# A change to a kernel

A Trainium2 kernel in raw Bass. Each change is traced through the code before it is run; then its result is given, and at the end why.

## The inputs

From the reference program:

~~~python
kernel_name = 'mk_recurrent_d1_jaxref_r4_5720d6'
~~~

The reference program's inputs, by name, type and shape:

~~~text
L0_attn_x: float32 [2, 2048, 256]
L0_attn_Ws: float32 [16, 256]
L0_attn_bs: float32 [16]
L0_attn_Wi: float32 [16, 256]
L0_attn_bi: float32 [16]
L0_attn_Wo: float32 [256, 16]
L0_attn_bo: float32 [256]
L0_attn_Wg: float32 [256, 256]
L0_attn_bg: float32 [256]
L0_attn_ln_w: float32 [256]
L0_attn_ln_b: float32 [256]
L0_attn_A: float32 [16, 16]
L0_ffn_input_ids: int32 [2, 128]
L0_ffn_gate_w: float32 [16, 256]
L0_ffn_gate_b: float32 [16]
L0_ffn_w13: float32 [16, 256, 256]
L0_ffn_w2: float32 [16, 256, 128]
L0_ffn_w13_s: float32 [256, 256]
L0_ffn_w2_s: float32 [256, 128]
~~~

## The kernel

This version passes the check below. Parts that the changes do not touch are left out, as marked.

~~~python
import concourse.bass as bass
from concourse import mybir
from contextlib import ExitStack
import numpy as np
PHASE_TILES = (12, 8, 12)
GROUP_TILES = (4, 4, 4, 8, 4, 4, 4)
EXPERTS, CHOICES, TILES = 16, 4, 32
FULL_FIRST = PHASE_TILES[0] * CHOICES - EXPERTS + 1
FULL_SECOND = (PHASE_TILES[0] + PHASE_TILES[1]) * CHOICES - 2 * EXPERTS + 1
MAIN_PAGES = TILES * CHOICES
PAGES = MAIN_PAGES + EXPERTS
def recurrent_gated_moe(nc: bass.Bass, x, w13t, w2t, router_wt, router_b, gate_wt, gate_b_row, state_wt, input_wt,
                        state_b, input_b, rec_at, out_wt, out_b_row, ln_w, ln_b, out, x_slots, y_slots,
                        h_states):
    f32, f16, bf16, i32, u32 = (mybir.dt.float32, mybir.dt.float16, mybir.dt.bfloat16, mybir.dt.int32,
                                mybir.dt.uint32)
    ALU, ACT, AX = mybir.AluOpType, mybir.ActivationFunctionType, mybir.AxisListType
    P = 128
    T, D = x.shape
    KD = D // P
    NT = T // P
    E = router_wt.shape[2]
    N = rec_at.shape[0]
    F = w2t.shape[0]
# ... lines 25 to 27 left out
    BT = 4
    NB = NT // BT
# ... lines 30 to 43 left out
    PAIRS = [*range(E, E + OPEN_AT, 2), *range(0, E, 2), *range(E + OPEN_AT, PAGES, 2)]
    NPAIR = len(PAIRS)
# ... lines 46 to 60 left out
    WG, W2 = KD * 2 * F, D
# ... lines 62 to 65 left out
    SLOTS = 3
# ... lines 67 to 72 left out
    STEPS = (WARM, L)
    VL = 8
    ROOT_GUESS, ROOT_STEPS = float(0x5F3759DF), 3
# ... lines 76 to 81 stand in the diff
    FIN_RING = 3
    XF_RING = 2
    XM_RING = 2
# ... lines 85 to 88 left out
    HEAD_FIRST = [sum(6 if a in TURN_AT else 4 for a in range(b)) for b in range(NB + 1)]
    PER_HEAD_STEP, PER_HALF_SCATTER, PER_HALF_GATHER = 1.4, 1.65, 1.3
    HEAD_FREE = 3
    HEAD_SCATTERS = HEAD_FREE + int(HEAD_FIRST[NB] * PER_HEAD_STEP)
    SCATTER_HALF, GATHER_HALF = 5, 74
    ctx = ExitStack()
    with ctx:
        def sb(name, shape, dt=f32):
            return ctx.enter_context(nc.sbuf_tensor(name, shape, dt))
        def sem(name):
            return ctx.enter_context(nc.semaphore(name))
        w_all = sb("w_all", [P, E, WE], f16)
        w_shared = sb("w_shared", [P, WE], f16)
        mix_sb = sb("mix_sb", [P, NT, D])
        sh_hT = sb("sh_hT", [P, 2, T], f16)
        xn_parts = sb("xn_parts", [P, XN_RING, BT, 2, D], f16)
# ... lines 105 to 109 left out
        H_rows = x_flat[:, 0:T // 2].bitcast(f16)
# ... lines 111 to 113 left out
        H_p = x_flat[:, r_at + 3 * BW:r_at + 4 * BW].bitcast(f16).rearrange("p (i c j) -> p i c j", i=2, j=L)
        u_tok = x_flat[:, r_at + BW:r_at + 2 * BW].rearrange("p (i g n) -> p i g n", i=BT, g=G)
        x_m = x_flat[:, r_at:r_at + XM_RING * FT * D].rearrange("p (r n d) -> p r n d", r=XM_RING, n=FT)
        f_at = r_at + XM_RING * FT * D
        x_fin = x_flat[:, f_at:f_at + XF_RING * FT * D].rearrange("p (r n d) -> p r n d", r=XF_RING, n=FT)
# ... lines 119 to 125 stand in the diff
        xT_at = [mix_sb[:, (b + 1) * BT:(b + 2) * BT, :].rearrange("p n d -> p (n d)") for b in range(NB - 1)]
        xT_at.append(y_ring[:, :, :, :].rearrange("p r b d -> p (r b d)")[:, 0:BT * D])
# ... lines 128 to 138 stand in the diff
            at[0] += width
            assert at[0] <= 6 * D
            v = v if dt is f32 else v.bitcast(dt)
            return v.rearrange(pattern, **dims) if pattern else v
        gate_f = scratch_of(KD * D, "p (k d) -> p k d", k=KD)
        state_f = scratch_of(2 * KD * N, "p (i k n) -> p i k n", i=2, k=KD)
        state_rep = scratch_of(KD * G * N, "p (k g n) -> p k g n", k=KD, g=G)
        state_sum = scratch_of(KD * N, "p (k n) -> p k n", k=KD)
        state_w = scratch_of(KD * N, "p (k n) -> p k n", k=KD)
        lnb_rep = scratch_of(KD * P, "p (k m) -> p k m", k=KD)
# ... lines 149 to 156 left out
        ident_f, ident_h = sb("ident_f", [P, P]), sb("ident_h", [P, P], f16)
        shift_f = sb("shift_f", [P, P])
        before_h, ones_h = sb("before_h", [P, P], f16), sb("ones_h", [P, P], f16)
        ones_col = sb("ones_col", [P, 1])
        zero_h = sb("zero_h", [P, 2 * D], f16)
        zero_e = sb("zero_e", [P, E])
        lnw_sb, lnb_sb = sb("lnw_sb", [P, KD]), sb("lnb_sb", [P, KD])
        router_f, rs_p = sb("router_f", [P, KD, E]), sb("rs_p", [P, 2, KD, RS], f16)
        router_bias = sb("router_bias", [P, E])
        gate_p = sb("gate_p", [P, 2, KD, D], f16)
# ... lines 167 to 170 left out
        bias_part = sb("bias_part", [1, 3, D], f16)
        outw_f, outw_c, outw_rows = sb("outw_f", [P, D]), sb("outw_c", [P, D], f16), sb("outw_rows", [P, D], f16)
# ... lines 173 to 179 left out
        idx_h = sb("idx_h", [P, GT, TOPK], f16)
        iota_e, open_row = sb("iota_e", [P, E], f16), sb("open_row", [P, E])
        place = sb("place", [P, 2])
        chosen = sb("chosen", [P, NT, TOPK, E], f16)
        chosen_2 = sb("chosen_2", [P, GT, 2, E], f16)
        chosen_any = sb("chosen_any", [P, NT, E], f16)
# ... lines 186 to 197 left out
        passed_h = sb("passed_h", [P, 1], f16)
# ... lines 199 to 205 left out
        bank = [ctx.enter_context(nc.psum_tensor(f"bank{i}", [P, 512], f32)) for i in range(8)]
        TP, ROUTE, SG, SU, GATE = [bank[0], bank[1]], [bank[2], bank[6]], bank[4], bank[5], bank[7]
        GATES = [GATE, bank[3]]
        RANK_BANK = [bank[3], bank[1], bank[7]]
# ... lines 210 to 216 stand in the diff
        ys_view = y_slots.rearrange("(b p) d -> p b d", p=P)
        def routed(n, part, tiles=1):
# ... lines 219 to 221 left out
        SCAN = bank[6]
# ... lines 223 to 245 left out
        x_slotted = [sem(f"x_slotted{b}") for b in range(NB)]
        xb_in = [sem(f"x_block_in{i}") for i in range(XB_RING)]
        y_out = [sem(f"y_out{i}") for i in range(YS_RING)]
# ... lines 249 to 258 left out
        x_lo, xT_lo, choose_step, any_done, page_step, slot_step = (
            sem("x_lo"), sem("xT_lo"), sem("choose_step"), sem("any_done"), sem("page_step"), sem("slot_step"))
        slots_made, passed_step, passed_int, experts_step = (sem("slots_made"), sem("passed_step"), sem("passed_int"),
                                                             sem("experts_step"))
        w_lo, sh_hidden, sh_lo, gate_pre = sem("w_lo"), sem("sh_hidden"), sem("sh_lo"), sem("gate_pre")
# ... lines 264 to 267 left out
        u_scaled, scan_carry, flag_step, h_lo_state = (sem("u_scaled"), sem("scan_carry"), sem("flag_step"),
                                                       sem("h_lo_state"))
        q_low_done = sem("q_low_done")
        pair_hidden, pair_lo, pair_hT = sem("pair_hidden"), sem("pair_lo"), sem("pair_hT")
        mix_gated, mix_done, combined, product, summed = (sem("mix_gated"), sem("mix_done"), sem("combined"),
                                                          sem("product"), sem("summed"))
# ... lines 274 to 287 stand in the diff
            eng.wait_ge(s, 1)
            eng.sem_inc(s, -1)
# ... lines 290 to 298 left out
        UNIT_PAIR = tuple(40 + 10 * c // 3 for c in range(10))
# ... lines 300 to 305 left out
        UNIT_SLOT = {SLOTS * p: c for c, p in enumerate(UNIT_PAIR)}
        MIX_SLOT = {93 + 6 * c: c for c in range(NU)}
        def mix_place(slot, offset):
            return MIX_SLOT.get(slot - offset)
# ... lines 310 to 313 left out
                    return p, at_ // 3 * 2 + at_ % 3
            return None
# ... lines 316 to 322 stand in the diff
            return [(k, j) for j in range(FT) for k in range(TOPK)]
        def xb_at(n):
            return (n + XB_SHIFT) % XB_RING
        def under(n):
            first, width = xb_at(n) * PW // 2, PW // 2
            stages = range(first // WH, (first + width - 1) // WH + 1)
            return [max(w for w in range(E + 1) if w % STAGES == i) for i in stages]
        def y_landed(n):
            return 16 * (n // YS_RING + 1)
        block = ctx.enter_context(nc.Block())
        @block.sync
        def _(eng):
# ... lines 335 to 344 left out
            def fill(s, first, end):
                rows = x_slots[first * P:end * P, :].rearrange("(p b) w -> p b w", p=P)
# ... lines 347 to 360 left out
            for b in range(X_RING, NB):
# ... lines 362 to 371 left out
            def load_blocks(n):
                b = PAIRS[n]
# ... lines 374 to 380 stand in the diff
                if n == PHASE_PAIR[2]:
# ... lines 382 to 388 stand in the diff
                eng.dma_start(ys_view[:, b:b + 2, :], y_ring[:, n % YS_RING, :, :]).then_inc(y_out[n % YS_RING], 16)
            def load_x_again(c):
# ... lines 391 to 414 left out
            def beside(slot):
# ... lines 416 to 422 left out
                    load_x_again(c)
                if (c := unit_place(slot, STORE)) is not None:
# ... lines 425 to 433 stand in the diff
                beside(SLOTS * n + 1)
                beside(SLOTS * n + 2)
            store_y(NPAIR - 1)
            for c in range(len(UNIT_PAIR), NU):
# ... lines 438 to 446 left out
        def _(eng):
            for t in (zero_h[:, :], ident_h[:, :], ident_f[:, :], shift_f[:, :], rec_bd[:, :], zero_e[:, :]):
# ... lines 449 to 457 left out
            for j, (t, base) in enumerate(((ident_h, 0), (ident_f, 0), (shift_f, N))):
# ... lines 459 to 466 left out
            def head_step(i):
                b = max(b for b in range(NB) if HEAD_FIRST[b] <= i)
# ... lines 469 to 475 left out
                elif at_ == 1:
                    eng.wait_ge(sh_up_u, b + 1)
                elif at_ == 2:
                    eng.wait_ge(gate_mm, 2 * b + 1)
                elif at_ == 3 and b in TURN_AT:
                    eng.wait_ge(logits, TURN_AT[b] + 1)
# ... lines 482 to 491 stand in the diff
                elif i >= HEAD_SCATTERS:
                    half_pair(SCATTER_HALF + int((i - HEAD_SCATTERS) / PER_HALF_SCATTER))
            def beside_gather(i):
                h = GATHER_HALF + int(i / PER_HALF_GATHER)
                if h <= 2 * NPAIR:
                    half_pair(h)
            def slot_x(s):
                for n in range(TILE0[s], TILE0[s] + PHASE_TILES[s]):
# ... lines 500 to 504 left out
                    for k in range(TOPK):
                        beside_scatter(n * TOPK + k)
                        eng.indirect_dma_start(
                            out=x_slots,
# ... lines 509 to 511 left out
            def gather_y(c):
                r = c % FIN_RING
                if c == 0 or READY_PAIR[c] > READY_PAIR[c - 1]:
                    for n in range(READY_PAIR[c] - YS_RING, READY_PAIR[c]):
                        eng.wait_ge(y_out[n % YS_RING], y_landed(n))
                if c == 0:
                    for b in range(NB):
# ... lines 519 to 531 left out
            eng.wait_ge(x_normed, NB)
# ... lines 533 to 536 left out
        def _(eng):
            def transposed(s, src_of, n, signal):
                tb = TP[s][:, :].bitcast(f16)
                for j in range(n):
                    t = eng.transpose(tb[:, j * P:(j + 1) * P], src_of(j), ident_h[:, :])
                t.then_inc(signal, 1)
            def x_transpose_part(b, part):
                s, made, taken = b % XN_RING, (x_hi, x_lo)[part], (xT_hi, xT_lo)[part]
                eng.wait_ge(made, b + 1)
                if b == NB - 1 and part == 1:
# ... lines 547 to 554 left out
            def route_batch(b):
                order = [(pa, pw, k) for k in range(KD) for pa in range(2) for pw in range(2)]
                eng.wait_ge(xT_hi, b + 1)
                eng.wait_ge(xT_lo, b + 1)
                if b:
                    eng.wait_ge(scored, b)
# ... lines 561 to 567 left out
            def rank(g):
# ... lines 569 to 571 left out
                if g == SECOND_GROUP:
                    eng.wait_ge(xT_lo, NB - 1)
# ... lines 574 to 606 left out
            def bias_products():
# ... lines 608 to 615 left out
                for k in range(KD):
                    mm = eng.matmul(GATE[:, 0:D], lnb_rep[:, k, :], gate_f[:, k, :], start=k == 0, stop=k == KD - 1)
                mm.then_inc(gate_b_mm, 1)
            def gates(b, half):
                if b == 0 and half == 0:
                    eng.wait_ge(gate_w_step, KD + 2)
                    eng.wait_ge(gate_b_step, 2)
                    eng.wait_ge(state_b_step, 2)
                elif b == 0:
# ... lines 625 to 627 left out
                else:
                    eng.wait_ge(gate_pre, 2 * b - 1 + half)
                for i2 in range(2):
                    i = half * 2 + i2
                    steps = [(k, pz, pw) for k in range(KD) for pz, pw in SPLIT3]
# ... lines 633 to 636 left out
            def shared_up(b):
# ... lines 638 to 642 left out
                for half, bk, signal in ((0, SG, sh_up_g), (1, SU, sh_up_u)):
                    steps = [(k, px, pw) for k in range(KD) for px, pw in SPLIT3]
                    for j, (k, px, pw) in enumerate(steps):
                        at_w = pw * WH + (2 * k + half) * F
                        mm = eng.matmul(bk[:, :], w_shared[:, at_w:at_w + F], xT[b][:, px, k, :], start=j == 0,
# ... lines 648 to 653 left out
            eng.wait_ge(state_step, KD + 4)
# ... lines 655 to 664 left out
            for b in range(NB):
# ... lines 666 to 676 left out
                if b < NB - 1:
# ... lines 678 to 687 left out
                    expert_value[b0 + i] = v
            def weights_of(b, first, end):
# ... lines 690 to 711 stand in the diff
                        load_experts(b)
# ... lines 713 to 739 stand in the diff
            def u_transpose():
                eng.wait_ge(u_scaled, 2)
                eng.wait_ge(diagonal, 2)
                eng.wait_ge(gate_pre, 2 * NB)
# ... lines 744 to 780 left out
            def out_mix(c):
# ... lines 782 to 786 left out
                for j in range(FT):
                    n = c * FT + j
                    mm = eng.matmul(SP[0][:, j * D:(j + 1) * D], H_rows[0:HK, n * P:(n + 1) * P], outw_rows[0:HK, :],
                                    start=True, stop=True)
                mm.then_inc(mix_mm, 1)
            def shared_down(c):
                if c == 0:
# ... lines 794 to 796 left out
                    eng.wait_ge(sh_hi, NB)
                    eng.wait_ge(sh_lo, NB)
                else:
                    eng.wait_ge(combined, FT * (TOPK * (c - 1) + 1))
                for j in range(FT):
                    n = c * FT + j
                    for i, (ph, pw) in enumerate(SPLIT3):
                        mm = eng.matmul(SP[1][:, j * D:(j + 1) * D], sh_hT[:, ph, n * P:(n + 1) * P],
                                        w_shared[:, pw * WH + WG:pw * WH + WG + W2], start=i == 0, stop=i == 2)
                mm.then_inc(sh_down, 1)
            def beside(slot):
# ... lines 808 to 822 left out
                if (c := mix_place(slot, 0)) is not None:
                    out_mix(c)
# ... lines 825 to 847 stand in the diff
        def _(eng):
            def norm_stats(b):
# ... lines 850 to 886 left out
            def x_low(b):
                s = b % XN_RING
                eng.wait_ge(x_hi, b + 1)
                eng.tensor_tensor(xn_parts[:, s, :, 1, :], xn_f[:, b % 2, :, :], xn_parts[:, s, :, 0, :],
                                  ALU.subtract).then_inc(x_lo, 1)
            def x_transposed(b):
                eng.wait_ge(x_t, 2 * b + 2)
                eng.tensor_copy(xT[b][:, 1, :, :], TP[1][:, :].bitcast(f16).rearrange("p (k t) -> p k t", k=KD))\
                    .then_inc(xT_lo, 1)
            def choose_scores(g):
                nt, at_ = GROUP_TILES[g], GRP_STEPS[g]
                r = slice(GRP0[g], GRP0[g] + nt)
                eng.wait_ge(scored, (GRP0[g] + nt - 1) // BT + 1)
# ... lines 900 to 937 left out
            def pages_first():
# ... lines 939 to 952 left out
                eng.scalar_tensor_tensor(out=first_row[:, :], in0=end, scalar=float(P), in1=full_rows[:, :], op0=ALU.mult,
                                         op1=ALU.subtract).then_inc(page_step, 1)
            def room_first():
                eng.wait_ge(page_step, 7)
                eng.scalar_tensor_tensor(out=room[0][:, :], in0=full_rows[:, :], scalar=float(P), in1=count_cols(0),
                                         op0=ALU.add, op1=ALU.subtract).then_inc(page_step, 1)
                eng.wait_ge(page_step, 8)
                eng.scalar_tensor_tensor(out=row_at[0][:, :], in0=open_row[:, :], scalar=float(P), in1=room[0][:, :],
                                         op0=ALU.add, op1=ALU.subtract).then_inc(page_step, 1)
            def pages_second():
# ... lines 963 to 967 left out
                eng.tensor_tensor(over[:, :], count_cols(1), room[0][:, :], ALU.subtract).then_inc(page_step, 1)
# ... lines 969 to 976 left out
                eng.tensor_tensor(part[:, :], touched, full, ALU.subtract).then_inc(page_step, 1)
# ... lines 978 to 984 left out
                eng.tensor_tensor(start_1[:, :], end_full, full, ALU.subtract).then_inc(page_step, 1)
                eng.wait_ge(page_step, base + 10)
                eng.scalar_tensor_tensor(out=jump_1[:, :], in0=start_1[:, :], scalar=float(P), in1=room[0][:, :],
                                         op0=ALU.mult, op1=ALU.subtract).then_inc(page_step, 1)
                eng.tensor_tensor(jump_2[:, :], end_part, part[:, :], ALU.subtract).then_inc(page_step, 1)
                eng.wait_ge(page_step, base + 12)
                eng.tensor_tensor(jump_1[:, :], jump_1[:, :], row_at[0][:, :], ALU.subtract).then_inc(page_step, 1)
                eng.tensor_tensor(jump_2[:, :], jump_2[:, :], end_full, ALU.subtract).then_inc(page_step, 1)
                eng.wait_ge(page_step, base + 14)
                eng.tensor_scalar(jump_2[:, :], jump_2[:, :], float(P), None, ALU.mult).then_inc(page_step, 1)
            def room_second():
# ... lines 996 to 998 left out
                eng.scalar_tensor_tensor(out=room[1][:, :], in0=touched, scalar=float(P), in1=over[:, :], op0=ALU.mult,
                                         op1=ALU.subtract).then_inc(page_step, 1)
# ... lines 1001 to 1007 left out
            def pages_over(g):
# ... lines 1009 to 1011 left out
                eng.tensor_tensor(over[:, :], count_cols(i + 1), room[i][:, :], ALU.subtract).then_inc(page_step, 1)
# ... lines 1013 to 1018 left out
            def pages_placed(g):
# ... lines 1020 to 1025 left out
                eng.tensor_tensor(start_1[:, :], end, new, ALU.subtract).then_inc(page_step, 1)
                eng.wait_ge(page_step, base + 6)
                eng.scalar_tensor_tensor(out=jump_1[:, :], in0=start_1[:, :], scalar=float(P), in1=room[i][:, :],
                                         op0=ALU.mult, op1=ALU.subtract).then_inc(page_step, 1)
                eng.wait_ge(page_step, base + 7)
                eng.tensor_tensor(jump_1[:, :], jump_1[:, :], row_at[i][:, :], ALU.subtract).then_inc(page_step, 1)
            def room_left(g):
# ... lines 1033 to 1036 left out
                eng.scalar_tensor_tensor(out=room[i + 1][:, :], in0=new, scalar=float(P), in1=over[:, :], op0=ALU.mult,
                                         op1=ALU.subtract).then_inc(page_step, 1)
# ... lines 1039 to 1097 left out
            def weights_low(n):
# ... lines 1099 to 1101 left out
                eng.scalar_tensor_tensor(out=dst[:, WH:WE], in0=st, scalar=WS, in1=dst[:, 0:WH], op0=ALU.mult,
                                         op1=ALU.subtract).then_inc(w_lo, 1)
            def state_weights():
# ... lines 1105 to 1109 left out
                eng.tensor_copy(state_rep[:, :, :, :],
                                state_sum[:, :, None, :].to_broadcast([P, KD, G, N])).then_inc(state_step, 1)
# ... lines 1112 to 1114 left out
                eng.wait_ge(state_step, 2 + KD)
                eng.tensor_copy(rs_p[:, 0, :, E:RS], state_w[:, :, :]).then_inc(state_step, 1)
                eng.wait_ge(state_step, 3 + KD)
                eng.tensor_tensor(rs_p[:, 1, :, E:RS], state_w[:, :, :], rs_p[:, 0, :, E:RS],
                                  ALU.subtract).then_inc(state_step, 1)
            def gate_bias_rows():
                eng.wait_ge(lnb_in, 16)
                eng.tensor_copy(lnb_rep[:, :, :], lnb_sb[:, :, None].to_broadcast([P, KD, P])).then_inc(gate_b_step, 1)
            def gate_weights():
# ... lines 1124 to 1131 left out
                eng.wait_ge(gate_w_step, KD)
                eng.tensor_copy(gate_p[:, 0, :, :], gate_f[:, :, :]).then_inc(gate_w_step, 1)
                eng.wait_ge(gate_w_step, KD + 1)
                eng.tensor_tensor(gate_p[:, 1, :, :], gate_f[:, :, :], gate_p[:, 0, :, :], ALU.subtract).then_inc(gate_w_step, 1)
# ... lines 1136 to 1144 left out
            def out_bias():
                eng.wait_ge(ob_in, 16)
                eng.tensor_scalar(bias_f[:, :], bias_in[:, :], WS, None, ALU.mult).then_inc(out_b_step, 1)
                for j in range(3):
                    eng.wait_ge(out_b_step, 1 + 2 * j)
                    eng.tensor_copy(bias_part[:, j, :], bias_f[:, :]).then_inc(out_b_step, 1)
                    if j < 2:
                        eng.wait_ge(out_b_step, 2 + 2 * j)
                        eng.tensor_tensor(bias_f[:, :], bias_f[:, :], bias_part[:, j, :], ALU.subtract).then_inc(out_b_step, 1)
            def out_weights():
# ... lines 1155 to 1157 left out
                eng.scalar_tensor_tensor(out=outw_rows[2 * N:4 * N, :], in0=outw_f[2 * N:4 * N, :], scalar=WS,
                                         in1=outw_c[2 * N:4 * N, :], op0=ALU.mult, op1=ALU.subtract).then_inc(outw_step, 1)
                eng.tensor_copy(outw_rows[0:2 * N, :], outw_c[0:2 * N, :]).then_inc(outw_step, 1)
            def shared_hidden(b):
                eng.wait_ge(sh_up_u, b + 1)
                eng.wait_ge(sh_silu_done, b + 1)
                if b:
                    eng.wait_ge(sh_hi, b)
                    eng.wait_ge(sh_lo, b)
                eng.scalar_tensor_tensor(out=sh_h[:, :], in0=SU[:, :], scalar=DESCALE, in1=sh_silu[:, :],
                                         op0=ALU.mult, op1=ALU.mult).then_inc(sh_hidden, 1)
            def shared_low(b):
                eng.wait_ge(sh_hi, b + 1)
                eng.tensor_tensor(sh_hT[:, 1, b * BW:(b + 1) * BW], sh_h[:, :], sh_hT[:, 0, b * BW:(b + 1) * BW],
                                  ALU.subtract).then_inc(sh_lo, 1)
            def gates(b, half):
# ... lines 1174 to 1183 left out
                last.then_inc(gate_pre, 1)
            def u_ratio(h):
                eng.wait_ge(logits, NB // 2 * (h + 1))
                eng.wait_ge(x_normed, NB)
                eng.wait_ge(ratio_step, 3 * NG)
                g0, g1 = h * G // 2, (h + 1) * G // 2
                eng.tensor_tensor(u_tok[:, :, g0:g1, :].rearrange("p i g n -> p g i n"),
                                  routed(h * NHALF, 1, NHALF).rearrange("p (g i) n -> p g i n", i=BT),
                                  z_ratio[:, h * NHALF:(h + 1) * NHALF].rearrange("p (g i) -> p g i", i=BT)[:, :, :, None]
                                  .to_broadcast([P, G // 2, BT, N]), ALU.mult).then_inc(u_scaled, 1)
# ... lines 1194 to 1196 left out
            eng.scalar_tensor_tensor(out=rs_p[:, 1, :, 0:E], in0=router_f[:, :, :], scalar=WS,
                                     in1=rs_p[:, 0, :, 0:E], op0=ALU.mult, op1=ALU.subtract).then_inc(router_split, 1)
# ... lines 1199 to 1313 left out
            def state_parts():
                eng.wait_ge(h_hi_state, 1)
                eng.scalar_tensor_tensor(out=H_p[:, 1, :, :], in0=H[1][:, :, :], scalar=XS, in1=H_p[:, 0, :, :],
# ... lines 1317 to 1323 stand in the diff
                eng.scalar_tensor_tensor(out=h_sb[:, n % 2, 0:nb, :], in0=gv[:, 0:nb, F:2 * F], scalar=DESCALE,
                                         in1=silu_sb[:, n % 2, 0:nb, :], op0=ALU.mult, op1=ALU.mult).then_inc(pair_hidden, 1)
# ... lines 1326 to 1340 stand in the diff
                eng.tensor_scalar(x_m[:, r, 1, :], x_m[:, r, 1, :], rstd2[:, 0, n:n + 1], q_bias[:, n:n + 1], ALU.mult,
                                  ALU.add).then_inc(q_low_done, 1)
            def out_gate(c):
                tiles = mix_sb[:, c * FT:(c + 1) * FT, :].rearrange("p n d -> p (n d)")
                eng.wait_ge(mix_mm, c + 1)
                if c == 0:
                    eng.wait_ge(gate_done, 2 * NB)
                eng.scalar_tensor_tensor(out=tiles, in0=tiles, scalar=1.0, in1=SP[0][:, :], op0=ALU.add,
# ... lines 1349 to 1356 left out
            def combine(c, k):
# ... lines 1358 to 1362 left out
                for j in range(FT):
# ... lines 1364 to 1368 left out
                    eng.scalar_tensor_tensor(out=acc, in0=fin_y[:, r, j, k, :], scalar=topk_w[:, n, k:k + 1],
                                             in1=SP[1][:, j * D:(j + 1) * D] if k == 0 else acc, op0=ALU.mult,
                                             op1=ALU.add).then_inc(combined, 1)
            LAST = NU - 1
            def combine_last(j, k):
# ... lines 1374 to 1381 left out
                eng.scalar_tensor_tensor(out=acc, in0=fin_y[:, r, j, k, :], scalar=topk_w[:, n, k:k + 1],
                                         in1=acc if k else SP[1][:, j * D:(j + 1) * D], op0=ALU.mult,
# ... lines 1384 to 1404 left out
            def beside(slot):
# ... lines 1406 to 1455 left out
                if (c := unit_place(slot, PRODUCT)) is not None:
                    multiply(c)
# ... lines 1458 to 1464 stand in the diff
                if (step := scan_place(SLOTS * n + 1)) is not None:
                    scan_sum(*step)
                if n + 1 < NPAIR:
                    pair_up(n + 1)
# ... lines 1469 to 1476 stand in the diff
                    if in_tail(c, 1 + k):
                        combine(c, k)
# ... lines 1479 to 1496 left out
        def _(eng):
# ... lines 1498 to 1511 left out
            def x_norm_values(b):
                eng.wait_ge(scale_step, SCALE_STEPS * (b // 2 + 1))
                if b >= 2:
                    eng.wait_ge(x_lo, b - 1)
# ... lines 1516 to 1520 left out
            def x_high(b):
# ... lines 1522 to 1524 left out
                eng.activation(xn_parts[:, b % XN_RING, :, 0, :], xn_f[:, b % 2, :, :], ACT.Copy).then_inc(x_hi, 1)
# ... lines 1526 to 1528 left out
            def x_transposed(b):
                eng.wait_ge(x_t, 2 * b + 1)
                if b == NB - 3:
                    eng.wait_ge(state_step, KD + 4)
                    eng.wait_ge(state_b_step, 2)
                    eng.wait_ge(gate_w_step, KD + 2)
                    eng.wait_ge(gate_b_step, 3)
                eng.activation(xT[b][:, 0, :, :], TP[0][:, :].bitcast(f16).rearrange("p (k t) -> p k t", k=KD),
                               ACT.Copy).then_inc(xT_hi, 1)
            def x_low_transposed(b):
                eng.wait_ge(x_t, 2 * b + 2)
                eng.activation(xT[b][:, 1, :, :], TP[1][:, :].bitcast(f16).rearrange("p (k t) -> p k t", k=KD),
                               ACT.Copy).then_inc(xT_lo, 1)
            def route_batch(b):
                eng.wait_ge(logits, b + 1)
                eng.activation(scores[:, b * BT:(b + 1) * BT, :], routed(b * BT, 0, BT), ACT.Tanh,
                               scale=0.5 * DESCALE).then_inc(scored, 1)
            def weights_high(n):
# ... lines 1547 to 1549 left out
                eng.activation(dst[:, 0:WH], w_stage[:, i, :], ACT.Copy, scale=WS).then_inc(w_hi, 1)
            def shared_up(b):
# ... lines 1552 to 1554 left out
                eng.activation(sh_silu[:, :], SG[:, :], ACT.Silu, scale=DESCALE).then_inc(sh_silu_done, 1)
            def shared_hidden(b):
                eng.wait_ge(sh_hidden, b + 1)
                eng.activation(sh_hT[:, 0, b * BW:(b + 1) * BW], sh_h[:, :], ACT.Copy).then_inc(sh_hi, 1)
            def gates(b, half):
                n = b * BT + half * 2
                eng.wait_ge(gate_pre, 2 * b + half + 1)
# ... lines 1562 to 1576 left out
            for b in range(NB):
# ... lines 1578 to 1589 left out
                if b < NB - 1:
# ... lines 1591 to 1604 left out
            def general_recurrence():
                v = differs(eng)
                with eng.If(v != 0):
                    with eng.Fori(0, PASSES):
                        for j in range(L):
# ... lines 1610 to 1644 stand in the diff
                eng.wait_ge(xm_in[r], 16 * (c // XM_RING + 1))
                eng.activation(x_m[:, r, 0, :], x_m[:, r, 0, :], ACT.Identity, bias=q_bias[:, n:n + 1],
                               scale=rstd2[:, 0, n:n + 1]).then_inc(q_done, 1)
# ... lines 1648 to 1651 left out
            def beside(slot):
# ... lines 1653 to 1663 left out
                if slot == PARTS:
                    eng.wait_ge(flag_step, 3)
                    eng.activation(H_p[:, 0, :, :], H[1][:, :, :], ACT.Copy, scale=XS).then_inc(h_hi_state, 1)
                if (c := mix_place(slot, 0)) is not None:
                    quiet_x(c)
# ... lines 1669 to 1680 stand in the diff
                if n < NPAIR:
# ... lines 1682 to 1689 stand in the diff
            for j in range(FT):
                s = fin_sum[:, (NU - 1) % FIN_RING, j, :]
                eng.wait_ge(combined, TOPK * (FT * (NU - 1) + j + 1))
                eng.activation(s, s, ACT.Silu, scale=1.0 / WS).then_inc(silu_done, 1)
def kernel(**inputs):
# ... lines 1695 to 1697 left out
    P = 128
    B, S, D = a["L0_attn_x"].shape
# ... lines 1700 to 1703 left out
    n_e, gu, _ = w13.shape
    n = a["L0_attn_A"].shape[0]
    arrays = {
        "x": a["L0_attn_x"].reshape(B * S, D),
        "w13t": w13.reshape(n_e, gu, D // P, P).transpose(3, 0, 2, 1).reshape(P, n_e, (D // P) * gu),
# ... lines 1709 to 1727 left out
    x_slots = nc.dram_tensor("x_slots", (PAGES * P, 2 * D), mybir.dt.float16, kind="Internal").ap()
    y_slots = nc.dram_tensor("y_slots", (PAGES * P, D), mybir.dt.float32, kind="Internal").ap()
    h_states = nc.dram_tensor("h_states", (P, B * S // (P // n) * 2), mybir.dt.float16, kind="Internal").ap()
    recurrent_gated_moe(nc, *args, out, x_slots, y_slots, h_states)
    r = run_bass_kernel_spmd(nc, [arrays], core_ids=[0])
    return r.results[0]["out"].reshape(B, S, D)
~~~

## The check

Each version is built for the chip and then run in the instruction-level simulator with its race detector on. The run must end, and the outputs must be finite and agree with the reference within bounds. A version can fail by a data race, a semaphore race, a deadlock, NaN or inf, wrong values, a read of memory that it has not written, or a refusal by the build. The simulator fills memory that was never written with NaN and refuses most reads of bytes that still belong to an earlier tile.

## Change 1, to the kernel above

~~~diff
--- before.py
+++ after.py
@@ -76,6 +76,9 @@
     SCALE_STEPS = 6 + 3 * ROOT_STEPS
     X_RING, XN_RING = 4, 6
     XB_RING, YS_RING, AHEAD = 6, 5, 5
+    H_BEHIND, DOWN_BEHIND = 2, 4
+    PASSES_OF_PAIRS = NPAIR + DOWN_BEHIND
+    UP_BANKS, INNER_RING = 3, 4
     XB_SHIFT = 2
     FT = 2
     NU = NT // FT
@@ -119,7 +122,7 @@
         PW = 2 * 2 * D
         xn_f = sb("xn_f", [P, 2, BT, D])
         xn_flat = xn_f[:, :, :, :].rearrange("p r b d -> p (r b d)")
-        xg_T = xn_flat[:, 0:PW].bitcast(f16).rearrange("p (s w) -> p s w", s=2)
+        h_parts = xn_flat[:, 0:PW].bitcast(f16).rearrange("p (s b i f) -> p s b i f", s=INNER_RING, b=2, i=2)
         silu_sb = xn_flat[:, PW:PW + 4 * F].rearrange("p (s b f) -> p s b f", s=2, b=2)
         h_sb = xn_flat[:, PW + 4 * F:PW + 8 * F].rearrange("p (s b f) -> p s b f", s=2, b=2)
         y_ring = sb("y_ring", [P, YS_RING, 2, D])
@@ -128,11 +131,11 @@
         xT = [v.bitcast(f16).rearrange("p (i k t) -> p i k t", i=2, k=KD) for v in xT_at]
         w_stage = sb("w_stage", [P, STAGES, WH])
         st_flat = w_stage[:, :, :].rearrange("p s w -> p (s w)")
-        x_blk = st_flat[:, 0:XB_RING * PW // 2].bitcast(f16).rearrange("p (r b w) -> p r b w", r=XB_RING, b=2)
+        x_blk = st_flat[:, 0:XB_RING * PW // 2].bitcast(f16).rearrange("p (r i k t) -> p r i k t", r=XB_RING, i=2, k=KD)
         sh_silu = sb("sh_silu", [P, BW])
         sh_h = sb("sh_h", [P, BW])
-        h_parts = sh_h[:, :].bitcast(f16).rearrange("p (s b i f) -> p s b i f", s=2, b=2, i=2)
-        hT_sb = sh_silu[:, :].bitcast(f16).rearrange("p (s b i f) -> p s b i f", s=2, b=2, i=2)
+        hT_at = [v[:, :].bitcast(f16).rearrange("p (s b i f) -> p s b i f", s=2, b=2, i=2)[:, s]
+                 for v in (sh_silu, sh_h) for s in range(2)]
         scratch, at = mix_sb[:, NT - 6:NT, :].rearrange("p n d -> p (n d)"), [0]
         def scratch_of(width, pattern=None, dt=f32, **dims):
             v = scratch[:, at[0]:at[0] + width]
@@ -210,7 +213,8 @@
         RANK_SETS = 3
         AT_COUNT, AT_EXPERTS = 192, 256
         EXPERT_BANK = [bank[3], bank[7], bank[7]]
-        GU, HT, YP, SP = [bank[2], bank[3]], bank[4], bank[5], [bank[6], bank[7]]
+        GU, HT, YP, SP = [bank[2], bank[3], bank[0]], bank[4], [bank[5], bank[1]], [bank[6], bank[7]]
+        HT_of = [HT[:, :].bitcast(f16)[:, s * 4 * P:(s + 1) * 4 * P] for s in range(2)]
         x_view = x.rearrange("(n p) d -> p n d", p=P)
         o_view = out.rearrange("(n p) d -> p n d", p=P)
         xs_view = x_slots.rearrange("(b p) w -> p b w", p=P)
@@ -274,14 +278,14 @@
         x_normed, x_hi, xT_hi, scored = sem("x_normed"), sem("x_hi"), sem("xT_hi"), sem("scored")
         w_hi, sh_silu_done, sh_hi, gate_done = sem("w_hi"), sem("sh_silu_done"), sem("sh_hi"), sem("gate_done")
         u_made, tanh_done, h_hi_state = sem("u_made"), sem("tanh_done"), sem("h_hi_state")
-        pair_xT, pair_silu, pair_hi, pair_y = sem("pair_xT"), sem("pair_silu"), sem("pair_hi"), sem("pair_y")
+        pair_silu, pair_hi, pair_y = sem("pair_silu"), sem("pair_hi"), sem("pair_y")
         q_done, silu_done = sem("q_done"), sem("silu_done")
         x_t, logits, ranked, counted, experts_mm = (sem("x_t"), sem("logits"), sem("ranked"), sem("counted"),
                                                     sem("experts_mm"))
         sh_up_g, sh_up_u, gate_mm, u_t = sem("sh_up_g"), sem("sh_up_u"), sem("gate_mm"), sem("u_t")
         state_b_mm, gate_b_mm = sem("state_b_mm"), sem("gate_b_mm")
         scan_mm, flag_mm, mix_mm, sh_down = sem("scan_mm"), sem("flag_mm"), sem("mix_mm"), sem("sh_down")
-        pair_t, pair_gu, pair_ht, pair_down = sem("pair_t"), sem("pair_gu"), sem("pair_ht"), sem("pair_down")
+        pair_gu, pair_ht, pair_down = sem("pair_gu"), sem("pair_ht"), sem("pair_down")
         fb_sum, fb_state, fb_next, fb_copied, fb_end_act, fb_end_dve = (
             sem(f"fb_{k}") for k in ("sum", "state", "next", "copied", "end_act", "end_dve"))
         def take(eng, s):
@@ -316,7 +320,7 @@
         def unit_place(slot, offset):
             return UNIT_SLOT.get(slot - offset)
         def in_tail(c, offset):
-            return c >= len(UNIT_PAIR) or SLOTS * UNIT_PAIR[c] + offset >= SLOTS * (NPAIR + 2)
+            return c >= len(UNIT_PAIR) or SLOTS * UNIT_PAIR[c] + offset >= SLOTS * PASSES_OF_PAIRS
         def tile_order(c):
             if c < NU - 1:
                 return [(k, j) for k in range(TOPK) for j in range(FT)]
@@ -374,7 +378,7 @@
                 if n < XB_RING:
                     eng.wait_ge(w_lo, max(under(n)) + 1)
                 if n >= XB_RING:
-                    eng.wait_ge(pair_t, n - XB_RING + 1)
+                    eng.wait_ge(pair_gu, n - XB_RING + 1)
                 if n in PHASE_PAIR:
                     for batch in PHASE_BATCHES[PHASE_PAIR.index(n)]:
                         eng.wait_ge(x_slotted[batch], 16 * TOPK * BT)
@@ -382,7 +386,8 @@
                     eng.wait_ge(filled[0], 16)
                     eng.wait_ge(filled[1], 16 * FILLED_AHEAD[1])
                     eng.wait_ge(filled[2], 16 * (FILLED_AHEAD[2] - FILLED_AHEAD[1]))
-                eng.dma_start(x_blk[:, xb_at(n), :, :], xs_view[:, b:b + 2, :]).then_inc(xb_in[n % XB_RING], 16)
+                eng.dma_start_transpose(x_blk[:, xb_at(n), :, :, :].rearrange("p i k t -> p (i k) t"),
+                                        x_slots[b * P:(b + 2) * P, :]).then_inc(xb_in[n % XB_RING], 16)
             def store_y(n):
                 b = PAIRS[n]
                 eng.wait_ge(pair_y, n + 1)
@@ -425,9 +430,9 @@
                     store_out(c)
             for n in range(AHEAD):
                 load_blocks(n)
-            for n in range(NPAIR + 2):
-                if n >= 3:
-                    store_y(n - 3)
+            for n in range(PASSES_OF_PAIRS):
+                if n >= DOWN_BEHIND + 1:
+                    store_y(n - DOWN_BEHIND - 1)
                 if n + AHEAD < NPAIR:
                     load_blocks(n + AHEAD)
                 beside(SLOTS * n)
@@ -482,10 +487,13 @@
                 elif at_ >= 3:
                     eng.wait_ge(gate_mm, 2 * b + 2)
             def half_pair(h):
+                m = h // 2
                 if h % 2:
-                    eng.wait_ge(pair_gu, h // 2 - 1)
+                    eng.wait_ge(pair_silu, m - 1)
+                elif m >= DOWN_BEHIND + 4:
+                    eng.wait_ge(pair_y, m - DOWN_BEHIND - 3)
                 else:
-                    eng.wait_ge(pair_t, h // 2)
+                    eng.wait_ge(pair_hidden, m - 2)
             def beside_scatter(i):
                 if HEAD_FREE <= i < HEAD_SCATTERS:
                     head_step(int((i - HEAD_FREE) / PER_HEAD_STEP))
@@ -690,22 +698,18 @@
                 if b < E:
                     return w_all[:, b, first:end]
                 return w_all[:, bass.ds(expert_value[b], 1), first:end]
-            def pair_x(n):
+            def pair_up(n):
+                gu = GU[n % UP_BANKS]
                 eng.wait_ge(xb_in[n % XB_RING], 16 * (n // XB_RING + 1))
-                if n >= 2:
-                    eng.wait_ge(pair_xT, n - 1)
+                if n >= UP_BANKS:
+                    eng.wait_ge(pair_hidden, n - UP_BANKS + 1)
                 elif n == 0:
-                    eng.wait_ge(xT_hi, NB)
-                else:
-                    eng.wait_ge(xT_lo, NB)
-                transposed(n % 2, lambda j: x_blk[:, xb_at(n), j // 4, (j % 4) * P:(j % 4 + 1) * P], 8, pair_t)
-            def pair_up(n):
-                gu = GU[n % 2]
-                eng.wait_ge(pair_xT, n + 1)
-                if n >= 2:
-                    eng.wait_ge(pair_hidden, n - 1)
+                    eng.wait_ge(scored, NB)
+                    eng.wait_ge(u_scaled, 1)
                 elif n == 1:
                     eng.wait_ge(gate_pre, 2 * NB)
+                else:
+                    eng.wait_ge(xT_hi, NB)
                 for j in range(2):
                     b = PAIRS[n] + j
                     if b >= E and b % VL == 0:
@@ -713,27 +717,29 @@
                     steps = [(k, px, pw) for k in range(KD) for px, pw in SPLIT3]
                     for i, (k, px, pw) in enumerate(steps):
                         mm = eng.matmul(
-                            gu[:, j * 2 * F:(j + 1) * 2 * F],
-                            xg_T[:, n % 2, ((j * 2 + px) * KD + k) * P:((j * 2 + px) * KD + k + 1) * P],
+                            gu[:, j * 2 * F:(j + 1) * 2 * F], x_blk[:, xb_at(n), px, k, j * P:(j + 1) * P],
                             weights_of(b, pw * WH + k * 2 * F, pw * WH + (k + 1) * 2 * F),
                             start=i == 0, stop=i == len(steps) - 1)
                 mm.then_inc(pair_gu, 1)
             def pair_h(n):
-                tb = HT[:, :].bitcast(f16)
                 eng.wait_ge(pair_lo, n + 1)
-                if n:
-                    eng.wait_ge(pair_hT, n)
+                if n >= 2:
+                    eng.wait_ge(pair_hT, n - 1)
                 for q in range(4):
-                    t = eng.transpose(tb[:, q * P:(q + 1) * P], h_parts[:, n % 2, q // 2, q % 2, :], ident_h[:, :])
+                    t = eng.transpose(HT_of[n % 2][:, q * P:(q + 1) * P], h_parts[:, n % INNER_RING, q // 2, q % 2, :],
+                                      ident_h[:, :])
                 t.then_inc(pair_ht, 1)
             def pair_y_down(n):
+                yp, hT = YP[n % 2], hT_at[n % INNER_RING]
                 eng.wait_ge(pair_hT, n + 1)
-                if n:
-                    eng.wait_ge(pair_y, n)
+                if n >= 2:
+                    eng.wait_ge(pair_y, n - 1)
+                elif n == 1:
+                    eng.wait_ge(xT_lo, NB)
                 for j in range(2):
                     for i, (ph, pw) in enumerate(SPLIT3):
                         mm = eng.matmul(
-                            YP[:, j * D:(j + 1) * D], hT_sb[:, n % 2, j, ph, :],
+                            yp[:, j * D:(j + 1) * D], hT[:, j, ph, :],
                             weights_of(PAIRS[n] + j, pw * WH + WG, pw * WH + WG + W2),
                             start=i == 0, stop=i == 2)
                 mm.then_inc(pair_down, 1)
@@ -825,23 +831,17 @@
                 if (c := unit_place(slot, 0)) is not None:
                     shared_down(c)
             gates(NB - 1, 1)
-            pair_x(0)
-            pair_x(1)
-            eng.wait_ge(scored, NB)
-            eng.wait_ge(u_scaled, 1)
             pair_up(0)
-            for n in range(NPAIR + 2):
-                if n + 2 < NPAIR:
-                    pair_x(n + 2)
+            for n in range(PASSES_OF_PAIRS):
                 beside(SLOTS * n)
                 if n + 1 < NPAIR:
                     pair_up(n + 1)
                 beside(SLOTS * n + 1)
-                if 1 <= n <= NPAIR:
-                    pair_h(n - 1)
+                if 0 <= n - H_BEHIND < NPAIR:
+                    pair_h(n - H_BEHIND)
                 beside(SLOTS * n + 2)
-                if n >= 2:
-                    pair_y_down(n - 2)
+                if n >= DOWN_BEHIND:
+                    pair_y_down(n - DOWN_BEHIND)
             for c in range(len(UNIT_PAIR), NU):
                 shared_down(c)
         @block.vector
@@ -1317,7 +1317,7 @@
                                          op0=ALU.mult, op1=ALU.subtract).then_inc(h_lo_state, 1)
             def pair_up(n):
                 nb = 2
-                gv = GU[n % 2][:, :].rearrange("p (b f) -> p b f", b=2)
+                gv = GU[n % UP_BANKS][:, :].rearrange("p (b f) -> p b f", b=2)
                 eng.wait_ge(pair_silu, n + 1)
                 if n >= 2:
                     eng.wait_ge(pair_lo, n - 1)
@@ -1326,15 +1326,14 @@
             def pair_split(n):
                 nb = 2
                 eng.wait_ge(pair_hi, n + 1)
-                eng.tensor_tensor(h_parts[:, n % 2, 0:nb, 1, :], h_sb[:, n % 2, 0:nb, :], h_parts[:, n % 2, 0:nb, 0, :],
-                                  ALU.subtract).then_inc(pair_lo, 1)
+                eng.tensor_tensor(h_parts[:, n % INNER_RING, 0:nb, 1, :], h_sb[:, n % 2, 0:nb, :],
+                                  h_parts[:, n % INNER_RING, 0:nb, 0, :], ALU.subtract).then_inc(pair_lo, 1)
             def pair_h(n):
-                w = 4 * P
                 eng.wait_ge(pair_ht, n + 1)
-                if n >= 2:
-                    eng.wait_ge(pair_down, n - 1)
-                eng.tensor_copy(hT_sb[:, n % 2, :, :, :].rearrange("p b i f -> p (b i f)")[:, 0:w],
-                                HT[:, :].bitcast(f16)[:, 0:w]).then_inc(pair_hT, 1)
+                if n >= INNER_RING:
+                    eng.wait_ge(pair_down, n - INNER_RING + 1)
+                eng.tensor_copy(hT_at[n % INNER_RING].rearrange("p b i f -> p (b i f)"),
+                                HT_of[n % 2]).then_inc(pair_hT, 1)
             def quiet_x(c):
                 r, n = c % XM_RING, c * FT + 1
                 eng.wait_ge(xm_in[r], 16 * (c // XM_RING + 1))
@@ -1458,7 +1457,7 @@
                 if (c := unit_place(slot, ADD)) is not None:
                     add_x(c)
             pair_up(0)
-            for n in range(NPAIR + 2):
+            for n in range(PASSES_OF_PAIRS):
                 if (step := scan_place(SLOTS * n)) is not None:
                     scan_sum(*step)
                 beside(SLOTS * n)
@@ -1469,8 +1468,8 @@
                 if n < NPAIR:
                     pair_split(n)
                 beside(SLOTS * n + 1)
-                if 1 <= n <= NPAIR:
-                    pair_h(n - 1)
+                if 0 <= n - H_BEHIND < NPAIR:
+                    pair_h(n - H_BEHIND)
                 beside(SLOTS * n + 2)
             for c in range(len(UNIT_PAIR) - 1, NU - 1):
                 for k in range(TOPK - 1):
@@ -1610,35 +1609,27 @@
                             take(eng, fb_sum)
                             eng.activation(H[1][:, :, j], SCAN[:, 0:C], ACT.Tanh).then_inc(fb_state, 1)
                     take(eng, fb_end_act)
-            def pair_x(n):
-                w = 8 * P
-                eng.wait_ge(pair_t, n + 1)
-                if n >= 2:
-                    eng.wait_ge(pair_gu, n - 1)
-                else:
-                    eng.wait_ge(x_lo, NB)
-                eng.activation(xg_T[:, n % 2, 0:w], TP[n % 2][:, :].bitcast(f16)[:, 0:w], ACT.Copy).then_inc(pair_xT, 1)
             def pair_up(n):
                 nb = 2
-                gv = GU[n % 2][:, :].rearrange("p (b f) -> p b f", b=2)
+                gv = GU[n % UP_BANKS][:, :].rearrange("p (b f) -> p b f", b=2)
                 eng.wait_ge(pair_gu, n + 1)
                 if n >= 2:
                     eng.wait_ge(pair_hidden, n - 1)
+                elif n == 0:
+                    eng.wait_ge(x_lo, NB)
                 eng.activation(silu_sb[:, n % 2, 0:nb, :], gv[:, 0:nb, 0:F], ACT.Silu, scale=DESCALE).then_inc(pair_silu, 1)
             def pair_split(n):
                 nb = 2
                 eng.wait_ge(pair_hidden, n + 1)
-                if n >= 2:
-                    eng.wait_ge(pair_ht, n - 1)
-                elif n == 0:
-                    eng.wait_ge(sh_lo, NB)
-                eng.activation(h_parts[:, n % 2, 0:nb, 0, :], h_sb[:, n % 2, 0:nb, :], ACT.Copy).then_inc(pair_hi, 1)
+                if n >= INNER_RING:
+                    eng.wait_ge(pair_ht, n - INNER_RING + 1)
+                eng.activation(h_parts[:, n % INNER_RING, 0:nb, 0, :], h_sb[:, n % 2, 0:nb, :], ACT.Copy).then_inc(pair_hi, 1)
             def pair_y_out(n):
                 nb = 2
                 eng.wait_ge(pair_down, n + 1)
                 if n >= YS_RING:
                     eng.wait_ge(y_out[n % YS_RING], y_landed(n - YS_RING))
-                eng.activation(y_ring[:, n % YS_RING, 0:nb, :].rearrange("p b d -> p (b d)"), YP[:, 0:nb * D],
+                eng.activation(y_ring[:, n % YS_RING, 0:nb, :].rearrange("p b d -> p (b d)"), YP[n % 2][:, 0:nb * D],
                                ACT.Copy).then_inc(pair_y, 1)
             def quiet_x(c):
                 r, n = c % XM_RING, c * FT
@@ -1669,12 +1660,8 @@
                 if (c := unit_place(slot, SILU)) is not None:
                     silu(c)
             gates(NB - 1, 1)
-            pair_x(0)
-            pair_x(1)
             pair_up(0)
-            for n in range(NPAIR + 2):
-                if n + 2 < NPAIR:
-                    pair_x(n + 2)
+            for n in range(PASSES_OF_PAIRS):
                 beside(SLOTS * n)
                 if n + 1 < NPAIR:
                     pair_up(n + 1)
@@ -1682,8 +1669,8 @@
                     pair_split(n)
                 beside(SLOTS * n + 1)
                 beside(SLOTS * n + 2)
-                if n >= 2:
-                    pair_y_out(n - 2)
+                if n >= DOWN_BEHIND:
+                    pair_y_out(n - DOWN_BEHIND)
             for c in range(len(UNIT_PAIR) - 1, NU - 1):
                 if in_tail(c, SILU):
                     silu(c)
~~~

### Trace

1. Hunks in order.
- Constants: H_BEHIND=2, DOWN_BEHIND=4, PASSES_OF_PAIRS=NPAIR+4, UP_BANKS=3, INNER_RING=4.
- xn_f: xg_T is replaced by a four-slot h_parts.
- w_stage: x_blk is re-viewed as (r i k t). hT_at has four slots over sh_silu and sh_h.
- PSUM: GU=banks 2,3,0; HT=bank 4 split into HT_of halves; YP=banks 5,1.
- Semaphores pair_xT and pair_t go.
- in_tail follows the new pass count.
- SP: load_blocks becomes a DMA transpose and its reuse wait becomes pair_gu; store_y runs at n-5.
- Pool: half_pair waits on pair_silu, pair_y or pair_hidden.
- PE: pair_x goes; pair_up, pair_h and pair_y_down get new rings and waits.
- DVE: pair_up, pair_split and pair_h are re-indexed, and pair_h runs at n-2.
- ACT: pair_x goes; pair_up, pair_split and pair_y_out are re-indexed, and pair_y_out runs at n-4.

2. Shapes. `YP[:, j * D:(j + 1) * D]` for j<2 in a 512-column bank fits D=256, and `gu[:, j * 2 * F:...]` fits F=128, so KD=2 and PW=1024. x_blk has 6·1024 f16 = 6·2·2·256, so t=256. h_parts has 2048 f16 = 4·2·2·128. Each hT_at slot is 512 f16, and each HT_of half is 512 f16 = 256 fp32 words of bank 4. All fit.

3. Does the transpose give the old operands? The source is x_slots [256, 512], with column i·256+k·128+p. The destination is [128, 4, 256] with middle index (i k) and t the row. Then `x_blk[:, xb_at(n), px, k, j * P:(j + 1) * P]` is part px, chunk k of block j, as the old xg_T was. The Trainium skill (DMA) allows a 2-byte transpose into SBUF from SP with partitions in multiples of 16. The only printed transposing stream is SP, so the two-stream corruption does not arise in the printed lines. Closed.

4. Is x_blk reused too early? The transpose into slot n waits `pair_gu, n - XB_RING + 1`, so pair n-6 has finished its matmuls. For n<6 the w_lo wait stands. Closed.

5. xn_f: silu_sb, h_sb and h_parts overwrite the normalised x. ACT waits `x_lo, NB` in pair_up(0). DVE's x_low is its own earlier work, and DVE waits pair_silu. h_parts slot n%4 waits `pair_ht, n - INNER_RING + 1`, so n=4 needs pair_ht 1. DVE's low half follows pair_hi. Closed.

6. hT_at: is sh_h overwritten at n=2 while still in use, now that ACT's `sh_lo, NB` wait is gone? DVE writes sh_h itself in pair_h(2). Its earlier readers are DVE's shared_low and ACT's shared_hidden, and shared_low(NB-1) waited `sh_hi, NB` on DVE. Reuse at n=4 waits pair_down 1. Closed.

7. GU. Pair 0, bank 2: `scored, NB` and `u_scaled, 1` are kept. Pair 1, bank 3: gate_pre 2·NB is kept. Pair 2, bank 0: `xT_hi, NB` covers ACT's read of TP[0]. Pair 3 waits pair_hidden 1, after both ACT's and DVE's reads of pair 0. Closed.

8. YP. Pair 0 in bank 5 follows pair_hT 1, which is after DVE's read of SU. Pair 1 in bank 1 waits `xT_lo, NB`. Pair 2 waits pair_y 1. Any rank reader of bank 1 is in left-out lines; the old pair_x(1) wrote that bank under the same xT_lo count and earlier. No fault is shown there.

9. Bank 4. PE's pair_h(n) transposes into HT_of[n%2] after `pair_lo, n+1` and, for n≥2, `pair_hT, n - 1`. pair_hT n-1 means that the copy of pair n-2 is done, so the same half is safe. The question is what orders these transposes against DVE's copy of pair n-1 out of the other half of the same bank.

10. Test with n=10. PE runs pair_h(9) in pass 11, raising pair_ht to 10, which releases DVE's pair_h(9): `eng.wait_ge(pair_ht, n + 1)` then a tensor_copy from HT_of[1]. PE goes on with pair_y_down(7), which needs pair_hT 8 and pair_y 6. In pass 12 come pair_up(13), needing pair_hidden 11, and pair_h(10), needing pair_lo 11 and pair_hT 9. The copy of pair 9 raises pair_hT to 10.

11. Do the other waits imply pair_hT 10? DVE's pass m does pair_up(m+1), pair_split(m), pair_h(m-2). pair_lo 11 comes in DVE pass 10 and pair_hidden 11 in pass 9, while the copy of pair 9 is in pass 11. xb_in 13 depends on pair_gu 8. At slots 33 to 36 no unit or mix is due (units start at pair 40, mixes at slot 93); the left-out scan work in beside is not visible. So the printed pair chain does not order the pass-12 transposes after DVE's read.

12. Does that matter when the bytes differ? The Trainium skill (PSUM) says that a TensorE write and a VectorE read of one bank and quadrant at the same time collide even at disjoint columns, and that PSUM must be guarded by bank × quadrant. Both halves use all 128 partitions of bank 4. The old pair_h waited pair_hT n, which kept the two apart. PE has 18 matmuls between the two groups, which often gives DVE time, but DVE may be late behind combine or scan work, and duration is not an order. This is a PSUM bank conflict with no semaphore.

13. Deadlock. SP pass n waits pair_y n-4, made in ACT pass n-1, which needs x loaded up to pair n, issued in SP pass n-5. pair_y_out(n) needs the store of n-5, in SP pass n, ahead of ACT pass n+4. PE pair_up(n+1) in pass n needs pair_hidden n-1, from DVE pass n-3. The loop's last store is NPAIR-2, and `store_y(NPAIR - 1)` follows. No cycle.

14. Pool pacing. At h=16, m=8 the wait is pair_y 1, needing PE pass 4; the old wait pair_t 8 needed PE pass 5. Odd h replaces pair_gu by the pair_silu behind it. Gather 8c starts near m=37+3c and needs about pass 34+3c, before unit c at 40+3.3c. Closed. Tail lines for unit 9 are partly left out; in_tail uses the same constant as the loops.

15. Weighing. The rings, data mapping and progress hold in the printed lines. The fault found is bank 4: PE's transposes of pair n are not ordered against DVE's copy of pair n-1. It recurs in most passes, so a detector that treats banks as the unit should meet it early. A detector that looks only at bytes, or at actual overlap in time, would let it through. The forecast is a PSUM bank conflict.

Verdict before the run: it fails with a data race (chance of passing: 42 in 100).

### Result

The version failed with a data race.

~~~text
PsumBankConflict: PSUM bank conflict (core 0): PE WRITE(bank4) and the earlier DVE READ(bank4) both use PSUM bank 4, partitions 0-31, and nothing orders them: the earlier instruction is DVE instruction #441 and engine PE is only synchronized with DVE instructions through #440.
Prior Instruction I-10536 : DVE TensorCopy wait:S[pair_down]>=1 out=[dt.float16@sh_silu_set:[[1024, 128], [1, 512]]] in=[dt.float16@bank4_set:[[1024, 128], [1, 512]]]  update:S[pair_hT]++1
Current Instruction I-3232 :  PE Matmult wait:S[pair_hT]>=4 out=[dt.float16@bank4_set+512:[[1024, 128], [1, 128]]] in=[dt.float16@ident_h_set:[[128, 128], [1, 128]], dt.float16@xn_f_set+512:[[4096, 128], [1, 128]]] start_tensor_calc=True stop_tensor_calc=True is_transpose=True tile_size=(128, 128) tile_position=(0, 0) 
~~~

## Trying a fix

Steps 9 to 12 found this fault. DVE's wait `pair_down` >= 1 marks the copy of pair 4; PE's `pair_hT` >= 4 at bank4+512 marks the transposes of pair 5. That copy makes the count 5, so PE must wait for `pair_hT, n`.

~~~diff
--- before.py
+++ after.py
@@ -724,6 +724,6 @@
             def pair_h(n):
                 eng.wait_ge(pair_lo, n + 1)
-                if n >= 2:
-                    eng.wait_ge(pair_hT, n - 1)
+                if n:
+                    eng.wait_ge(pair_hT, n)
                 for q in range(4):
                     t = eng.transpose(HT_of[n % 2][:, q * P:(q + 1) * P], h_parts[:, n % INNER_RING, q // 2, q % 2, :],
~~~

The transposes of pair n now follow DVE's copy of pair n-1, so bank 4 has one user at a time. That copy belongs to DVE pass n+1 and needs only PE work up to pass n+1, while the transposes come in PE pass n+2: no cycle. `GU` and `YP` give consecutive pairs separate banks, so the slip does not recur there. A later fault in left-out scan or tail lines could still have been hidden. Chance of passing: 77 in 100.

The patched version passed the check.

The run confirms that `eng.wait_ge(pair_hT, n)` closes the conflict, that no cycle follows and that no later fault was hidden from this check; the patched version was not run on a chip. The patch cures the fault and adds no more order than the bank rule asks. It gives up the overlap of PE's transposes with DVE's copy of the previous pair, so the halves in `HT_of` no longer double-buffer. Without a second bank the overlap cannot return, and `GU`, `HT`, `YP` and `SP` already name all eight, so the transposes would have to share one of theirs.

## Why change 1 failed

The rule, in the message and in the Trainium skill's PSUM page, goes by bank and quadrant, so disjoint halves do not help. The original `if n: eng.wait_ge(pair_hT, n)` kept the two apart.

On hardware the two collide whenever they overlap in time: the same page gives a PSUM_COLLISION error and mostly wrong data for the reader, even at disjoint columns.

The trace in hindsight. The forecast before the first run was right, by the real cause. Steps 9 to 12 decided it. The result settles step 15's doubt about a byte-only detector.

One gap, in step 11: what it says of slots 33 to 36 holds, but the range leaves out slot 37, since `beside(SLOTS * n + 1)` in pass 12 precedes `pair_h(10)`; units (from slot 120) and mixes (from 93) are still not due.

Step 11 rested on left-out scan work. The run named neighbouring pairs other than the trace's 9 and 10; why earlier pairs were not reported is not shown. Steps 8 and 14 also leaned on left-out lines. The patched version passed, so the check found no second fault behind this one.

To carry over. When one PSUM bank is split by columns between accesses of two different engines among TensorE, VectorE and ScalarE, check that the waits still order those accesses wherever they share a bank and quadrant, because disjoint columns do not separate them.
